# A change to a kernel

A Trainium2 kernel in raw Bass. Each change is traced through the code before it is run; then its result is given, and at the end why.

## The inputs

The reference program's inputs, by name, type and shape:

~~~text
x: float32 [4, 512, 128]
ctx_1024: float32 [4, 32, 128]
mask_1_bf0: bool [1]
L0_attn_Wq: float32 [128, 1024]
L0_attn_Wk: float32 [128, 1024]
L0_attn_Wv: float32 [128, 1024]
L0_attn_Wg: float32 [128, 1024]
L0_attn_Wa: float32 [128, 16]
L0_attn_ba: float32 [16]
L0_attn_Wo: float32 [1024, 128]
L0_attn_gn_w: float32 [1024]
L0_attn_gn_b: float32 [1024]
L0_xattn_W1: float32 [128, 128]
L0_xattn_b1: float32 [128]
L0_xattn_W2: float32 [128, 128]
L0_xattn_b2: float32 [128]
L0_xattn_W3: float32 [128, 128]
L0_ffn_Wqkv: float32 [6, 128, 3072]
L0_ffn_q_scale: float32 [6, 64]
L0_ffn_k_scale: float32 [6, 64]
L0_ffn_Wo: float32 [6, 1024, 128]
L0_ffn_ln_g: float32 [6, 128]
L0_ffn_ln_b: float32 [6, 128]
L0_ffn_W1: float32 [6, 128, 682]
L0_ffn_b1: float32 [6, 682]
L0_ffn_W2: float32 [6, 341, 128]
L0_ffn_b2: float32 [6, 128]
~~~

## The kernel

This version passes the check below. Parts that the changes do not touch are left out, as marked.

~~~python
import numpy as np
import concourse.bass as bass
from concourse import mybir
F32 = mybir.dt.float32
ALU = mybir.AluOpType
ACT = mybir.ActivationFunctionType
AX = mybir.AxisListType.X
PARTS = 128
def due(value):
    return not isinstance(value, int) or value > 0
def carver(arena):
    at = [0]
    def carve(*shape):
        n = int(np.prod(shape))
        a = at[0]
        at[0] += n
        v = arena[:, a:a + n]
        if len(shape) == 2:
            v = v.rearrange('p (a b) -> p a b', b=shape[1])
        if len(shape) == 3:
            v = v.rearrange('p (a b c) -> p a b c', b=shape[1], c=shape[2])
        return v
    return carve
def decoder(nc, io, LAYERS=6):
    BATCHES = 4
    SEQ = 512
    BLOCKS = 4
    FFN_PASSES = LAYERS * BATCHES
    ALL_BLOCKS = FFN_PASSES * BLOCKS
    def sb(name, shape):
        return nc.alloc_sbuf_tensor(name, shape, F32)
# ... lines 32 to 39 left out
    layer_vecs = sb('vec', [PARTS, 9 * LAYERS])
# ... lines 41 to 65 left out
    probs_t = cv(8, 128)
# ... lines 67 to 130 left out
    ident_bf16 = nc.alloc_sbuf_tensor('ident_bf16', [PARTS, 128], BF16)
    causal_bf16_mask = nc.alloc_sbuf_tensor('mkb', [PARTS, 128], BF16)
    psum = nc.alloc_psum_tensor('ps', [PARTS, 8, 512], F32)
    bank_x = psum[:, 0:2, :]
    bank_y = psum[:, 2:4, :]
    bank_z = psum[:, 4:6, :]
    bank_f = psum[:, 6:8, :]
    flat = lambda ap: ap.rearrange('p a b -> p (a b)')
    x_loaded = nc.alloc_semaphore('x_loaded')
    wq_loaded = nc.alloc_semaphore('wq_loaded')
    wk_loaded = nc.alloc_semaphore('wk_loaded')
    wv_loaded = nc.alloc_semaphore('wv_loaded')
    wo_loaded = nc.alloc_semaphore('wo_loaded')
    w1_loaded = nc.alloc_semaphore('w1_loaded')
    w2_loaded = nc.alloc_semaphore('w2_loaded')
    constants_loaded = nc.alloc_semaphore('constants_loaded')
    zeroed = nc.alloc_semaphore('zeroed')
    block_shifted = nc.alloc_semaphore('block_shifted')
    q_projected = nc.alloc_semaphore('q_projected')
    k_projected = nc.alloc_semaphore('k_projected')
    q_squared = nc.alloc_semaphore('q_squared')
    k_squared = nc.alloc_semaphore('k_squared')
    k_sums = nc.alloc_semaphore('k_sums')
    tables_scaled = nc.alloc_semaphore('tables_scaled')
    q_cos = nc.alloc_semaphore('q_cos')
    q_sin = nc.alloc_semaphore('q_sin')
    k_cos = nc.alloc_semaphore('k_cos')
    k_sin = nc.alloc_semaphore('k_sin')
    q_rotated = nc.alloc_semaphore('q_rotated')
    k_rotated = nc.alloc_semaphore('k_rotated')
    q_normed = nc.alloc_semaphore('q_normed')
    k_normed = nc.alloc_semaphore('k_normed')
    q_turned = nc.alloc_semaphore('q_turned')
    k_turned = nc.alloc_semaphore('k_turned')
    q_turned_copied = nc.alloc_semaphore('q_turned_copied')
    k_turned_copied = nc.alloc_semaphore('k_turned_copied')
    scores_ready = nc.alloc_semaphore('scores_ready')
    scores_max = nc.alloc_semaphore('scores_max')
    scores_shifted = nc.alloc_semaphore('scores_shifted')
    probs_exp = nc.alloc_semaphore('probs_exp')
    probs_sum = nc.alloc_semaphore('probs_sum')
    probs_inverse = nc.alloc_semaphore('probs_inverse')
    probs_ready = nc.alloc_semaphore('probs_ready')
    probs_turned = nc.alloc_semaphore('probs_turned')
    probs_turned_copied = nc.alloc_semaphore('probs_turned_copied')
    heads_weighed = nc.alloc_semaphore('heads_weighed')
    x_updated = nc.alloc_semaphore('x_updated')
    attn_small_loaded = nc.alloc_semaphore('attn_small_loaded')
    causal_bf16 = nc.alloc_semaphore('causal_bf16')
    attn_projected = nc.alloc_semaphore('attn_projected')
    attn_activated = nc.alloc_semaphore('attn_activated')
    alpha_projected = nc.alloc_semaphore('alpha_projected')
    alpha_abs = nc.alloc_semaphore('alpha_abs')
    alpha_exp = nc.alloc_semaphore('alpha_exp')
    alpha_log = nc.alloc_semaphore('alpha_log')
    alpha_positive = nc.alloc_semaphore('alpha_positive')
    log_alpha_ready = nc.alloc_semaphore('log_alpha_ready')
    tail_sums = nc.alloc_semaphore('tail_sums')
    tail_decays = nc.alloc_semaphore('tail_decays')
    chunk_values = nc.alloc_semaphore('chunk_values')
    chunk_values_copied = nc.alloc_semaphore('chunk_values_copied')
    segment_operand = nc.alloc_semaphore('segment_operand')
    segment_sums = nc.alloc_semaphore('segment_sums')
    segment_decays = nc.alloc_semaphore('segment_decays')
    chunk_keys = nc.alloc_semaphore('chunk_keys')
    chunk_keys_decayed = nc.alloc_semaphore('chunk_keys_decayed')
    head_sums = nc.alloc_semaphore('head_sums')
    head_decays = nc.alloc_semaphore('head_decays')
    queries_decayed = nc.alloc_semaphore('queries_decayed')
    chunk_scores = nc.alloc_semaphore('chunk_scores')
    chunk_scores_decayed = nc.alloc_semaphore('chunk_scores_decayed')
    chunk_out = nc.alloc_semaphore('chunk_out')
    chunk_out_copied = nc.alloc_semaphore('chunk_out_copied')
    state_update = nc.alloc_semaphore('state_update')
    state_ready = nc.alloc_semaphore('state_ready')
    state_decayed = nc.alloc_semaphore('state_decayed')
    norm_stats = nc.alloc_semaphore('norm_stats')
    norm_aggregated = nc.alloc_semaphore('norm_aggregated')
    group_means = nc.alloc_semaphore('group_means')
    mean_offsets = nc.alloc_semaphore('mean_offsets')
    mean_offsets_squared = nc.alloc_semaphore('mean_offsets_squared')
    group_spread = nc.alloc_semaphore('group_spread')
    group_variances = nc.alloc_semaphore('group_variances')
    group_log = nc.alloc_semaphore('group_log')
    group_inverse = nc.alloc_semaphore('group_inverse')
    group_scale = nc.alloc_semaphore('group_scale')
    group_shift = nc.alloc_semaphore('group_shift')
    group_bias = nc.alloc_semaphore('group_bias')
    heads_normed = nc.alloc_semaphore('heads_normed')
    heads_gated = nc.alloc_semaphore('heads_gated')
    attn_out = nc.alloc_semaphore('attn_out')
    ln_input = nc.alloc_semaphore('ln_input')
    ln_mean = nc.alloc_semaphore('ln_mean')
    ln_centred = nc.alloc_semaphore('ln_centred')
    ln_squared = nc.alloc_semaphore('ln_squared')
    ln_variance = nc.alloc_semaphore('ln_variance')
    ln_log = nc.alloc_semaphore('ln_log')
    ln_inverse = nc.alloc_semaphore('ln_inverse')
    ln_done = nc.alloc_semaphore('ln_done')
    ctx_keys = nc.alloc_semaphore('ctx_keys')
    ctx_keys_copied = nc.alloc_semaphore('ctx_keys_copied')
    ctx_folded = nc.alloc_semaphore('ctx_folded')
    ctx_copied = nc.alloc_semaphore('ctx_copied')
    ctx_bias = nc.alloc_semaphore('ctx_bias')
    ctx_values = nc.alloc_semaphore('ctx_values')
    cross_logits = nc.alloc_semaphore('cross_logits')
    cross_max = nc.alloc_semaphore('cross_max')
    cross_shifted = nc.alloc_semaphore('cross_shifted')
    cross_exp = nc.alloc_semaphore('cross_exp')
    cross_sum = nc.alloc_semaphore('cross_sum')
    cross_inverse = nc.alloc_semaphore('cross_inverse')
    cross_probs = nc.alloc_semaphore('cross_probs')
    cross_turned = nc.alloc_semaphore('cross_turned')
    cross_turned_copied = nc.alloc_semaphore('cross_turned_copied')
    cross_out = nc.alloc_semaphore('cross_out')
    heads_turned_copied = nc.alloc_semaphore('heads_turned_copied')
    attn_projected_out = nc.alloc_semaphore('attn_projected_out')
    x_plus_attn = nc.alloc_semaphore('x_plus_attn')
    ffn_shifted = nc.alloc_semaphore('ffn_shifted')
    ffn_centred = nc.alloc_semaphore('ffn_centred')
    ffn_log = nc.alloc_semaphore('ffn_log')
    ffn_inverse = nc.alloc_semaphore('ffn_inverse')
    ffn_input = nc.alloc_semaphore('ffn_input')
    hidden_ready = nc.alloc_semaphore('hidden_ready')
    gate_gelu = nc.alloc_semaphore('gate_gelu')
    hidden_gated = nc.alloc_semaphore('hidden_gated')
    ffn_out = nc.alloc_semaphore('ffn_out')
    out_stored = nc.alloc_semaphore('out_stored')
    attn_wq_loaded = nc.alloc_semaphore('attn_wq_loaded')
    attn_wk_loaded = nc.alloc_semaphore('attn_wk_loaded')
    attn_wg_loaded = nc.alloc_semaphore('attn_wg_loaded')
    attn_wv_loaded = nc.alloc_semaphore('attn_wv_loaded')
    attn_wo_loaded = nc.alloc_semaphore('attn_wo_loaded')
    norm_consts_loaded = nc.alloc_semaphore('norm_consts_loaded')
    alpha_biased = nc.alloc_semaphore('alpha_biased')
    inter_done = nc.alloc_semaphore('inter_done')
    x_plus_out = nc.alloc_semaphore('x_plus_out')
    values_ready = nc.alloc_semaphore('values_ready')
    values_copied = nc.alloc_semaphore('values_copied')
    windows_loaded = nc.alloc_semaphore('windows_loaded')
    mask_seeded = nc.alloc_semaphore('mask_seeded')
    q_sums = nc.alloc_semaphore('q_sums')
    keys_carried = nc.alloc_semaphore('keys_carried')
    rank_sums = nc.alloc_semaphore('rank_sums')
    ranks_ready = nc.alloc_semaphore('ranks_ready')
    ranks_spread = nc.alloc_semaphore('ranks_spread')
    segments_masked = nc.alloc_semaphore('segments_masked')
    x_first_loaded = nc.alloc_semaphore('x_first_loaded')
    alpha_w_loaded = nc.alloc_semaphore('alpha_w_loaded')
    q_clamped = nc.alloc_semaphore('q_clamped')
    k_clamped = nc.alloc_semaphore('k_clamped')
    q_norms_log = nc.alloc_semaphore('q_norms_log')
    k_norms_log = nc.alloc_semaphore('k_norms_log')
    q_inverse = nc.alloc_semaphore('q_inverse')
    k_inverse = nc.alloc_semaphore('k_inverse')
    gates_ready = nc.alloc_semaphore('gates_ready')
    ffn_turned = nc.alloc_semaphore('ffn_turned')
    ffn_sampled = nc.alloc_semaphore('ffn_sampled')
    ffn_moments = nc.alloc_semaphore('ffn_moments')
    ffn_returned = nc.alloc_semaphore('ffn_returned')
    HIDDEN_CHUNKS = [128, 128, 85]
    DIRECT = ((0, 1), (1, 3))
    LAST_CENTRED = (0, 1, 2, 0)
    LAST_VARIANCE = (4, 5, 3, 1)
    def stages(g):
        n = g % 4
        f = g // 4 - 2
        fo = g // 4 - 1 if n > 1 else None
        return (n, g < ALL_BLOCKS, 1 <= g <= ALL_BLOCKS, 2 <= g <= ALL_BLOCKS + 1, 3 <= g <= ALL_BLOCKS + 2, f if 0 <= f else None, fo if fo is not None and fo >= 0 else None)
    with nc.Block() as block:
        @block.sync
        def _(sp):
            sp.dma_start(w_alpha, io['a_wa']).then_inc(alpha_w_loaded, 16)
            sp.dma_start(x_all[:, 0:SEQ], io['x'][:, 0:SEQ]).then_inc(x_first_loaded, 16)
            sp.dma_start(x_all[:, SEQ:BATCHES * SEQ], io['x'][:, SEQ:BATCHES * SEQ]).then_inc(x_loaded, 16)
# ... lines 306 to 324 left out
            def ffn_w(l):
                sp.dma_start(w_o[:, :, :], io['wo'][l].rearrange('(c p) n -> p c n', p=PARTS)).then_inc(wo_loaded, 16)
            def w1(l):
                sp.dma_start(w_1[:, :], io['w1'][l]).then_inc(w1_loaded, 16)
            def w2(l):
                sp.dma_start(w_2[:, 0:2, :], io['w2'][l, 0:256, :].rearrange('(c p) n -> p c n', p=PARTS)).then_inc(w2_loaded, 16)
                sp.dma_start(w_2[0:85, 2, :], io['w2'][l, 256:341, :]).then_inc(w2_loaded, 16)
            ffn_w(0)
            w1(0)
            w2(0)
            def windows(m):
                own = v_rows[:, m % 2, :]
                before = v_rows[:, (m + 1) % 2, :]
                for q in range(2):
                    sp.wait_ge(values_copied, 2 * m + 1 + q)
                    at = 64 * q
                    cols = slice(512 * q, 512 * q + 512)
                    for w in (2, 3) if q == 0 else (1, 2):
                        sp.dma_start(v_win[at:at + 64, m % 2, w, :], own[32 * w - 32:32 * w + 32, cols]).then_inc(windows_loaded, 16)
                    sp.dma_start(v_win[at + 32:at + 64, m % 2, 0, :], own[0:32, cols]).then_inc(windows_loaded, 16)
                    sp.dma_start(v_win[at:at + 32, m % 2, 0, :], zero_rows[0:32, :] if m % 4 == 0 else before[96:128, cols]).then_inc(windows_loaded, 16)
            sp.wait_ge(zeroed, 7)
            for l in range(LAYERS):
                for j in range(16):
                    m = 16 * l + j
                    if j == 14 and l < LAYERS - 1:
                        sp.wait_ge(q_projected, l * 16 + 16)
                        sp.dma_start(w_q[:, :], io['wqkv'][l + 1, :, 0:1024]).then_inc(wq_loaded, 16)
                    windows(m)
                    if j == 14 and l < LAYERS - 1:
                        sp.wait_ge(k_projected, 2 * (l * 16 + 16))
                        sp.dma_start(w_k[:, :], io['wqkv'][l + 1, :, 1024:2048]).then_inc(wk_loaded, 16)
                        sp.wait_ge(values_ready, 2 * (l * 16 + 16))
                        sp.dma_start(w_v[:, :], io['wqkv'][l + 1, :, 2048:3072]).then_inc(wv_loaded, 16)
                    if l and j == 2:
                        sp.wait_ge(attn_projected_out, l * 4)
# ... lines 361 to 372 left out
        def _(pe):
            mm = nc.tensor.matmul
            def attn_setup():
# ... lines 376 to 382 left out
                pe.wait_ge(attn_small_loaded, 16 * 8)
                mm(psum[:, 0, 0:128], w_cross[:, 0, :], ctx_t, start=True, stop=True).then_inc(ctx_keys, 1)
                mm(psum[:, 3, 0:128], ctx_t, w_cross[:, 2, :], start=True, stop=True).then_inc(ctx_values, 1)
                pe.wait_ge(ctx_keys_copied, 1)
                mm(psum[:, 1, 0:128], w_cross[:, 1, :], ctx_k, start=True, stop=True).then_inc(ctx_folded, 1)
                mm(psum[0:1, 2, 0:128], b_cross[:, 0:1], ctx_k, start=True, stop=True).then_inc(ctx_bias, 1)
            def attn_project(b, t):
                w = (w_q, w_k, w_gate)[t // 8]
                i = 24 * b + t
                if t >= 4:
                    pe.wait_ge(attn_activated, i - 3)
                elif b:
                    pe.wait_ge(chunk_scores_decayed, 8 * b - (t < 2))
                mm(psum[:, t % 4, :], w[:, t % 8 * 128:t % 8 * 128 + 128], x_all[:, b * SEQ:b * SEQ + SEQ], start=True, stop=True).then_inc(attn_projected, 1)
            def group_mean(b):
                pe.wait_ge(norm_aggregated, b + 1)
                mm(psum[:, 5, 0:8], head_mean_w, chan_mean_var[:, :, 0], start=True, stop=True).then_inc(group_means, 1)
            def group_variance(b):
                pe.wait_ge(group_spread, b + 1)
                mm(psum[:, 5, 8:16], head_mean_w, group_vars[:, 0, :], start=True, stop=True).then_inc(group_variances, 1)
            def attn_output(b, c):
                if c == 0:
                    pe.wait_ge(chunk_out_copied, 4 * b + 4)
                pe.wait_ge(heads_gated, 8 * b + c + 1)
                m = mm(psum[:, 7, :], w_o[:, c, :], attn_heads[:, c, :], start=c == 0, stop=c == 7)
                if c == 7:
                    m.then_inc(attn_out, 1)
            def rank_sum(b):
                if b:
                    pe.wait_ge(chunk_out_copied, 4 * b)
                pe.wait_ge(ranks_spread, b + 1)
                for n in range(4):
                    m = mm(psum[:, 6, n * 128:n * 128 + 128], rank_spread[:, n * 128:n * 128 + 128], triangles[:, 0, :], start=True, stop=True)
                m.then_inc(rank_sums, 1)
            def segments(k, half):
                n = k % 4
                if n == 0:
                    pe.wait_ge(ranks_ready, k // 2 + 2)
                pe.wait_ge(segments_masked, 2 * k + 1 + half)
                for j in (2 * half, 2 * half + 1):
                    m = mm(psum[:, j, :], rank_weights[32 * j:32 * j + 8, n * 128:n * 128 + 128], rank_operand[32 * j:32 * j + 8, n % 2, :, :], start=False, stop=True, skip_group_check=True)
                m.then_inc(segment_sums, 1)
            def pair_products(k, half):
                n = k % 4
                nn = slice(n * 128, n * 128 + 128)
                pe.wait_ge(segment_decays, 2 * k + 1 + half)
                for c in range(4):
                    for q in range(2):
                        m = mm(psum[:, 2 * half + q, c * 128:c * 128 + 128], k_act[64 * q:64 * q + 64, 4 * half + c, nn], q_act[64 * q:64 * q + 64, 4 * half + c, nn], start=c == 0, stop=True, skip_group_check=True)
                m.then_inc(chunk_scores, 1)
# ... lines 433 to 490 left out
            def attention():
                attn_setup()
                pe.wait_ge(log_alpha_ready, 1)
                mm(psum[:, 5, 0:256], triangles[:, 1, :], log_alpha, start=True, stop=True).then_inc(tail_sums, 1)
                rank_sum(0)
                pe.wait_ge(ctx_copied, 3)
                for b in range(BATCHES):
# ... lines 498 to 524 left out
                    for n in range(4):
                        chunk(b, n)
            def norm_mean(i, bank, at):
                if i < 4:
                    pe.wait_ge(x_plus_out, i + 1)
                else:
                    pe.wait_ge(ln_input, i - 3)
                mm(psum[:, bank, :], mean_w[:, :], at, start=True, stop=True).then_inc(ln_mean, 1)
            def norm_variance(i, bank):
                pe.wait_ge(ln_squared, i + 1)
                mm(psum[:, bank, :], mean_w[:, :], ln_spread_buf[:, i % 4, :], start=True, stop=True).then_inc(ln_variance, 1)
            def cross():
                last = BATCHES - 1
# ... lines 538 to 560 left out
                for b in range(BATCHES):
                    mm(psum[:, b, :], ctx_v[32 * b:32 * b + 32, :], cross_p_t[32 * b:32 * b + 32, :], start=True, stop=True).then_inc(cross_out, 1)
                for b in range(BATCHES):
                    norm_mean(4 + b, 4 + b, ln_out_buf[:, b, :])
                for b in range(2):
                    norm_variance(4 + b, 4 + b)
            def project(R, w, half, at):
                return mm(R[:, half, :], x_shift[:, 32 + at * 128:160 + at * 128], w[:, half * 512:half * 512 + 512], start=True, stop=True)
            def turn(R, src, first=0, last=8):
                for t in range(first, last):
                    m = nc.tensor.transpose(flat(R)[:, t * 128:t * 128 + 128], src[:, t * 128:t * 128 + 128], ident[:, :])
                return m
            def hid_gate(k, R):
                M = HIDDEN_CHUNKS[k]
                mm(R[0:M, 0, :], w_1[:, 341 + k * 128:341 + k * 128 + M], ffn_in[:, :], start=True, stop=True).then_inc(gates_ready, 1)
            def hid_value(k, R):
                M = HIDDEN_CHUNKS[k]
                mm(R[0:M, 1, :], w_1[:, k * 128:k * 128 + M], ffn_in[:, :], start=True, stop=True).then_inc(hidden_ready, 1)
            def hid(k, R):
                hid_gate(k, R)
                hid_value(k, R)
            def project_out(f, first, last):
                if first == 0:
                    pe.wait_ge(wo_loaded, 16 * (f // 4 + 1))
                    pe.wait_ge(heads_turned_copied, 8 * f + 8)
                    if due(f):
                        pe.wait_ge(gate_gelu, 3 * f)
                for k in range(first, last):
                    m = mm(bank_f[:, 0, :], w_o[:, k, :], heads_t[:, k, 128 * (f % 2):128 * (f % 2) + 512], start=k == 0, stop=k == 7)
                if last == 8:
                    m.then_inc(attn_projected_out, 1)
            def turn_tokens(f):
                pe.wait_ge(ffn_shifted, f + 1)
                pe.wait_ge(x_updated, f + 4)
                for j in range(4):
                    m = nc.tensor.transpose(bank_f[:, 1, j * 128:j * 128 + 128], ffn_x[:, j * 128:j * 128 + 128], ident[:, :])
                m.then_inc(ffn_turned, 1)
            def turn_back(f):
                pe.wait_ge(ffn_centred, f + 1)
                pe.wait_ge(x_plus_attn, f + 1)
                for j in range(4):
                    m = nc.tensor.transpose(bank_f[:, 0, j * 128:j * 128 + 128], centred[:, j, :], ident[:, :])
                m.then_inc(ffn_returned, 1)
            def ffn_project(f, first, last):
                if first == 0:
                    pe.wait_ge(hidden_gated, 3 * f + 3)
                    pe.wait_ge(w2_loaded, 32 * (f // 4 + 1))
                for k in range(first, last):
                    m = mm(bank_f[:, 1, :], w_2[0:HIDDEN_CHUNKS[k], k, :], hidden[0:HIDDEN_CHUNKS[k], k, :], start=k == 0, stop=k == 2)
                if last == 3:
                    m.then_inc(ffn_out, 1)
            def queries(g):
                pe.wait_ge(block_shifted, 2 * (g + 1))
                pe.wait_ge(wq_loaded, 16 * (g // 16 + 1))
                project(bank_z, w_q, 0, g % 4)
                project(bank_z, w_q, 1, g % 4).then_inc(q_projected, 1)
            def step(g, n, a, b, c, d, f, fo):
                par0 = (n - 1) % 2
                nb = (n - 1) % 4
                def scores(first, last):
                    for c8 in range(first, last):
                        for q in range(2):
                            for w in range(4):
                                kc = 32 + 128 * par0 + 32 * (w - 1)
                                m = mm(bank_x[32 * w:32 * w + 32, q, c8 * 64:c8 * 64 + 64], q_t[64 * q:64 * q + 64, c8, 32 * w:32 * w + 32], k_t[64 * q:64 * q + 64, c8, kc:kc + 64], start=False, stop=True, skip_group_check=True)
                    return m
                def span(q, w):
                    if (q, w) in DIRECT:
                        return v_rows[64 * q:64 * q + 64, n % 2, 512 * q:512 * q + 512]
                    return v_win[64 * q:64 * q + 64, n % 2, w, :]
                def weigh(first, last):
                    for c8 in range(first, last):
                        for w in range(4):
                            for q in range(2):
                                m = mm(flat(bank_y)[64 * q:64 * q + 64, c8 * 128 + 32 * w:c8 * 128 + 32 * w + 32], span(q, w)[:, c8 * 64:c8 * 64 + 64], probs_t[64 * q:64 * q + 64, c8, 32 * w:32 * w + 32], start=True, stop=True)
                    return m
                if b:
                    pe.wait_ge(wv_loaded, 16 * ((g - 1) // 16 + 1))
                    if due(g - 1):
                        pe.wait_ge(scores_shifted, g - 1)
                    for q in range(2):
                        mm(bank_x[:, q, :].rearrange('p (c d) -> p c d', d=64), x_shift[:, 32 + nb * 128:160 + nb * 128], w_v[:, :].rearrange('p (c q d) -> p q c d', q=2, d=64)[:, q], start=True, stop=True).then_inc(values_ready, 1)
                if f is not None and n == 1:
                    pe.wait_ge(w1_loaded, 16 * (f // 4 + 1))
                    pe.wait_ge(ffn_input, f + 1)
                    hid(0, bank_f)
                if f is not None and n == 0:
# ... lines 648 to 652 left out
                if b:
                    pe.wait_ge(k_normed, g)
                    for half in range(2):
                        if d:
                            pe.wait_ge(heads_turned_copied, 2 * g - 5 + half)
                        turn(bank_y, qk_norm[:, 1, :], 4 * half, 4 * half + 4).then_inc(k_turned, 1)
                if f is not None and n == 1:
                    pe.wait_ge(hidden_gated, 3 * f + 1)
# ... lines 661 to 671 left out
                if a:
                    pe.wait_ge(wk_loaded, 16 * (g // 16 + 1))
                    for half in range(2):
                        if due(g):
                            pe.wait_ge(k_turned_copied, 2 * g - 1 + half)
                        project(bank_y, w_k, half, n).then_inc(k_projected, 1)
                if b:
                    pe.wait_ge(k_turned_copied, 2 * g)
# ... lines 680 to 702 left out
                    if not b:
                        pe.wait_ge(q_sin, g + 1)
                    if c:
                        pe.wait_ge(probs_turned_copied, g - 1)
                    queries(g + 1)
                if c:
                    if a:
                        pe.wait_ge(k_sin, 2 * g + 2)
                    pe.wait_ge(probs_turned_copied, g - 1)
                    pe.wait_ge(windows_loaded, 128 * (g - 1))
                    if d and not b:
                        pe.wait_ge(heads_turned_copied, 2 * g - 4)
                    weigh(0, 8).then_inc(heads_weighed, 1)
            def last_centre(b):
                pe.wait_ge(ln_input, 5 + b)
                mm(psum[:, LAST_CENTRED[b], :], centre_w[:, :], ln_in_buf[:, b, :], start=True, stop=True).then_inc(ln_mean, 1)
            def last_variance(b):
                pe.wait_ge(ln_squared, 9 + b)
                mm(psum[:, LAST_VARIANCE[b], :], mean_w[:, :], ln_square_buf[:, b, :], start=True, stop=True).then_inc(ln_variance, 1)
            def finish():
                f = FFN_PASSES - 1
                last_variance(0)
                last_variance(1)
                last_centre(2)
                turn_tokens(f)
# ... lines 728 to 752 left out
        def _(act):
            A = nc.scalar.activation
            LNEXP = 'natural_log_exp_and_others'
            GELU = 'gelu_and_others'
            nc.scalar.preload_act_table_set(LNEXP)
            def attn_activate(b, t):
                act.wait_ge(attn_projected, 24 * b + t + 1)
                if b and t >= 16:
                    act.wait_ge(heads_gated, 8 * (b - 1) + t - 15)
                if b and t == 0:
                    act.wait_ge(chunk_scores, 8 * b)
                if b and t == 8:
                    act.wait_ge(chunk_keys, 3 * b)
                A((q_act, k_act, gate_act)[t // 8][:, t % 8, :], psum[:, t % 4, :], ACT.Silu if t < 16 else ACT.Sigmoid).then_inc(attn_activated, 1)
            def group_inverse_std(b):
                act.wait_ge(group_variances, b + 1)
                A(group_vars[:, 1, :], psum[:, 5, 8:16], ACT.Ln, bias=tiny[:, 0:1]).then_inc(group_log, 1)
                act.wait_ge(group_log, b + 1)
                A(group_vars[:, 1, :], group_vars[:, 1, :], ACT.Exp, scale=-0.5).then_inc(group_inverse, 1)
            def pair_decays(k, half):
                act.wait_ge(segment_sums, 2 * k + 1 + half)
                if k:
                    act.wait_ge(chunk_scores_decayed, 2 * k - 1 + half)
                A(pair_decay[:, 8 * half:8 * half + 8, :], psum[:, 2 * half:2 * half + 2, :].rearrange('p a (b c) -> p (a b) c', c=128), ACT.Exp).then_inc(segment_decays, 1)
            def mask_segments(k, half):
                if k % 4:
                    act.wait_ge(chunk_scores_decayed, 2 * k - 1 + half)
                else:
                    act.wait_ge(attn_activated, 6 * k + 22 + 2 * half)
                    if k == 0:
                        act.wait_ge(causal_bf16, 2)
                A(psum[:, 2 * half:2 * half + 2, :].rearrange('p a (b c) -> p (a b) c', c=128), causal_bf16_mask[:, :].unsqueeze(1).broadcast_to([PARTS, 8, 128]), ACT.Copy).then_inc(segments_masked, 1)
            def chunk(b, n):
# ... lines 786 to 789 left out
                if k:
                    act.wait_ge(chunk_out, k)
                    act.wait_ge(state_update, 3 * b + n)
                A(v_chunk, flat(psum[:, 4:6, :]), ACT.Copy).then_inc(chunk_values_copied, 1)
                if n > 0:
                    act.wait_ge(head_sums, 3 * b + n)
# ... lines 796 to 832 left out
            def norm_square(i):
                act.wait_ge(ln_centred, i + 1)
                A(ln_spread_buf[:, i % 4, :], ln_centred_buf[:, i % 4, :], ACT.Square).then_inc(ln_squared, 1)
            def norm_inverse(i, bank):
                act.wait_ge(ln_variance, i + 1)
                A(ln_spread_buf[:, i % 4, :], psum[:, bank, :], ACT.Ln, bias=tiny[:, 0:1]).then_inc(ln_log, 1)
                act.wait_ge(ln_log, i + 1)
                A(ln_spread_buf[:, i % 4, :], ln_spread_buf[:, i % 4, :], ACT.Exp, scale=-0.5).then_inc(ln_inverse, 1)
# ... lines 841 to 860 left out
            def gelu(f, k, R):
                M = HIDDEN_CHUNKS[k]
                act.wait_ge(gates_ready, 3 * f + k + 1)
                if k == 0:
                    if due(f):
                        act.wait_ge(hidden_gated, 3 * f)
                A(gate[0:M, k, :], R[0:M, 0, :], ACT.Gelu, bias=layer_vecs[0:M, f // 4 * 9 + 3 + k:f // 4 * 9 + 4 + k]).then_inc(gate_gelu, 1)
            def inverse(f):
                act.wait_ge(ffn_moments, f + 1)
                if due(f):
                    act.wait_ge(ffn_centred, f)
                A(ffn_rstd[:, :], ffn_moment[:, :, 1], ACT.Ln, bias=tiny[:, 0:1]).then_inc(ffn_log, 1)
                act.wait_ge(ffn_log, f + 1)
                A(ffn_rstd[:, :], ffn_rstd[:, :], ACT.Exp, scale=-0.5).then_inc(ffn_inverse, 1)
            def copy_heads(g):
                bt, n = g // 4, g % 4
                slot = 4 if bt % 2 and n == 0 else n
                act.wait_ge(heads_weighed, g + 1)
                if due(bt - (n == 0)):
                    act.wait_ge(attn_projected_out, bt - (n == 0))
                for half in range(2):
                    A(heads_t[:, 4 * half:4 * half + 4, slot * 128:slot * 128 + 128], bank_y[:, half, :].rearrange('p (c t) -> p c t', t=128), ACT.Copy).then_inc(heads_turned_copied, 1)
            def square_queries(g):
                act.wait_ge(q_projected, g + 1)
                if due(g):
                    act.wait_ge(q_sums, g)
                A(squares[:, 0, :], flat(bank_z), ACT.Square).then_inc(q_squared, 1)
            def invert_norms(g, j):
                clamped, logs, inverse_done, normed_ = ((q_clamped, q_norms_log, q_inverse, q_normed), (k_clamped, k_norms_log, k_inverse, k_normed))[j]
                act.wait_ge(clamped, g + 1)
                A(norm_logs[:, 16 * j:16 * j + 16], sq_clamped[:, 16 * j:16 * j + 16], ACT.Ln).then_inc(logs, 1)
                act.wait_ge(logs, g + 1)
                if due(g):
                    act.wait_ge(normed_, g)
                A(inv_norms[:, j, :], norm_logs[:, 16 * j:16 * j + 16], ACT.Exp, scale=-0.5).then_inc(inverse_done, 1)
            def step(g, n, a, b, c, d, f, fo):
# ... lines 897 to 906 left out
                if b:
                    for q in range(2):
                        act.wait_ge(values_ready, 2 * g - 1 + q)
                        if due(g - 2):
                            act.wait_ge(heads_weighed, g - 2)
                        if due(g - 1):
                            act.wait_ge(windows_loaded, 128 * (g - 1))
# ... lines 914 to 920 left out
                if b:
                    for half in range(2):
                        act.wait_ge(k_turned, 2 * g - 1 + half)
                        if due(g - 1):
                            act.wait_ge(scores_ready, g - 1)
                        A(k_t[:, 4 * half:4 * half + 4, 32 + 128 * par:160 + 128 * par], bank_y[:, half, :].rearrange('p (c t) -> p c t', t=128), ACT.Copy).then_inc(k_turned_copied, 1)
                if f is not None and n == 1:
                    gelu(f, 2, bank_f)
# ... lines 929 to 941 left out
                if a:
                    for half in range(2):
                        act.wait_ge(k_projected, 2 * g + 1 + half)
                        if due(g):
                            act.wait_ge(k_sums, g)
                        A(squares[:, 1, 512 * half:512 * half + 512], bank_y[:, half, :], ACT.Square).then_inc(k_squared, 1)
                if a and late:
                    invert_norms(g, 0)
                if c:
                    act.wait_ge(probs_turned, g - 1)
                    if due(g - 2):
                        act.wait_ge(heads_weighed, g - 2)
                    A(probs_t[:, :, :], turned(bank_z), ACT.Copy).then_inc(probs_turned_copied, 1)
                if f is not None and n == 0 and g + 1 < ALL_BLOCKS:
                    square_queries(g + 1)
# ... lines 957 to 963 left out
            def last_square(b):
                act.wait_ge(ln_mean, 9 + b)
                A(ln_square_buf[:, b, :], psum[:, LAST_CENTRED[b], :], ACT.Square).then_inc(ln_squared, 1)
            def last_inverse(b):
                act.wait_ge(ln_variance, 9 + b)
                A(ln_square_buf[:, b, :], psum[:, LAST_VARIANCE[b], :], ACT.Ln, bias=tiny[:, 0:1]).then_inc(ln_log, 1)
                act.wait_ge(ln_log, 9 + b)
                A(ln_square_buf[:, b, :], ln_square_buf[:, b, :], ACT.Exp, scale=-0.5).then_inc(ln_inverse, 1)
# ... lines 972 to 997 left out
        def _(dve):
            V = nc.vector
# ... lines 1000 to 1003 left out
            def gated(f, k, R):
                M = HIDDEN_CHUNKS[k]
                dve.wait_ge(gate_gelu, 3 * f + k + 1)
                dve.wait_ge(hidden_ready, 3 * f + k + 1)
                if k == 0:
                    if due(f):
                        dve.wait_ge(ffn_out, f)
                V.scalar_tensor_tensor(out=hidden[0:M, k, :], in0=R[0:M, 1, :], scalar=layer_vecs[0:M, f // 4 * 9 + k:f // 4 * 9 + k + 1], in1=gate[0:M, k, :], op0=ALU.add, op1=ALU.mult).then_inc(hidden_gated, 1)
            def rotary_cos(g, n, j, src, cols, done):
                at = g // 16 * 1024 + (8 * j + n) * 64
                heads_in = (cols.stop - cols.start) // 64
                V.tensor_tensor(h16(cos_part[:, j, cols]), h16(src), rotary_tabs[:, at:at + 64].unsqueeze(1).broadcast_to([PARTS, heads_in, 64]), ALU.mult).then_inc(done, 1)
            def rotary_sin(g, n, j, src, cols, done):
                at = g // 16 * 1024 + (8 * j + n) * 64 + 256
                heads_in = (cols.stop - cols.start) // 64
                V.tensor_tensor(halves(sin_part[:, j, cols]), halves(src)[:, :, ::-1, :], rotary_tabs[:, at:at + 64].rearrange('p (s d) -> p s d', d=32).unsqueeze(1).broadcast_to([PARTS, heads_in, 2, 32]), ALU.mult).then_inc(done, 1)
            places = lambda f: ((0, 128, 384), (128, 512, 0)) if f % 2 else ((0, 512, 0),)
            def add_projected(f):
                dve.wait_ge(attn_projected_out, f + 1)
                if due(f):
                    dve.wait_ge(ffn_turned, f)
                xo = f % 4 * 512
                for first, last, at in places(f):
                    end = min(last, 511)
                    V.tensor_tensor(ffn_x[0:64, first:last], bank_f[0:64, 0, at:at + last - first], x_all[0:64, xo + first:xo + last], ALU.add)
                    m = V.tensor_tensor(ffn_x[64:128, first + 1:end + 1], bank_f[64:128, 0, at:at + end - first], x_all[64:128, xo + first:xo + end], ALU.add)
                m.then_inc(ffn_shifted, 1)
            def add_to_x(f):
                dve.wait_ge(ffn_shifted, f + 1)
                xo = f % 4 * 512
                for first, last, at in places(f):
                    xc = x_all[:, xo + first:xo + last]
                    m = V.tensor_tensor(xc, bank_f[:, 0, at:at + last - first], xc, ALU.add)
                m.then_inc(x_plus_attn, 1)
# ... lines 1038 to 1050 left out
            def norm(f):
                dve.wait_ge(ffn_inverse, f + 1)
                if due(f):
                    dve.wait_ge(ffn_returned, f)
                for j in range(4):
                    m = V.tensor_scalar(centred[:, j, :], bank_f[:, 1, j * 128:j * 128 + 128], ffn_moment[:, j, 0:1], ffn_rstd[:, j:j + 1], ALU.subtract, ALU.mult)
                m.then_inc(ffn_centred, 1)
            def affine(f):
                dve.wait_ge(ffn_returned, f + 1)
                if due(f):
                    dve.wait_ge(hidden_ready, 3 * f)
                V.tensor_scalar(ffn_in[:, :], bank_f[:, 0, :], layer_vecs[:, f // 4 * 9 + 6:f // 4 * 9 + 7], layer_vecs[:, f // 4 * 9 + 7:f // 4 * 9 + 8], ALU.mult, ALU.add).then_inc(ffn_input, 1)
            def update(f):
                dve.wait_ge(ffn_out, f + 1)
                xc = x_all[:, f % 4 * 512:f % 4 * 512 + 512]
                V.scalar_tensor_tensor(out=xc, in0=bank_f[:, 1, :], scalar=layer_vecs[:, f // 4 * 9 + 8:f // 4 * 9 + 9], in1=xc, op0=ALU.add, op1=ALU.add).then_inc(x_updated, 1)
            def sums(j, g):
                squared, done, clamped, logs = ((q_squared, q_sums, q_clamped, q_norms_log), (k_squared, k_sums, k_clamped, k_norms_log))[j]
                dve.wait_ge(squared, (j + 1) * (g + 1))
                if due(g):
                    dve.wait_ge(clamped, g)
                V.tensor_reduce(sq_sums[:, j, :, 0], h16(squares[:, j, :]), AX, ALU.add).then_inc(done, 1)
                dve.wait_ge(done, g + 1)
                if due(g):
                    dve.wait_ge(logs, g)
                V.tensor_reduce(sq_clamped[:, 16 * j:16 * j + 16], sq_sums[:, j, :, :], AX, ALU.max).then_inc(clamped, 1)
# ... lines 1077 to 1130 left out
            def last_add(b):
                xb = slice(b * SEQ, b * SEQ + SEQ)
                dve.wait_ge(x_updated, FFN_PASSES + 1 + b)
                if b == 0:
                    dve.wait_ge(k_sums, ALL_BLOCKS)
                    dve.wait_ge(k_normed, ALL_BLOCKS)
                V.tensor_tensor(ln_in_buf[:, b, :], x_all[:, xb], x_residual[:, xb], ALU.add).then_inc(ln_input, 1)
            def last_scale(b):
                dve.wait_ge(ln_inverse, 9 + b)
                V.tensor_tensor(x_all[:, b * SEQ:b * SEQ + SEQ], psum[:, LAST_CENTRED[b], :], ln_square_buf[:, b, :], ALU.mult).then_inc(ln_done, 1)
# ... lines 1141 to 1156 left out
            def cross_setup():
                dve.wait_ge(ctx_keys, 1)
                V.tensor_scalar(ctx_k, psum[:, 0, 0:128], b_cross[:, 1:2], None, ALU.add).then_inc(ctx_keys_copied, 1)
                dve.wait_ge(ctx_values, 1)
                V.tensor_copy(ctx_v, psum[:, 3, 0:128]).then_inc(ctx_copied, 1)
                dve.wait_ge(ctx_folded, 1)
                V.tensor_copy(ctx_k_folded, psum[:, 1, 0:128]).then_inc(ctx_copied, 1)
                dve.wait_ge(ctx_bias, 1)
                V.tensor_copy(ctx_k_bias[0:1, :], psum[0:1, 2, 0:128]).then_inc(ctx_copied, 1)
            def chunk(b, n):
                k = 4 * b + n
                nn = slice(n * 128, n * 128 + 128)
                if n < 3:
                    dve.wait_ge(chunk_keys, 3 * b + n + 1)
                    dve.wait_ge(tail_decays, 1)
                    if due(3 * b + n):
                        dve.wait_ge(state_update, 3 * b + n)
                    V.tensor_tensor(k_decayed.rearrange('p (h d) -> p h d', d=64), flat(psum[:, 6:8, :]).rearrange('p (h d) -> p h d', d=64), tail_decay[:, k, :].unsqueeze(2).broadcast_to([PARTS, 16, 64]), ALU.mult).then_inc(chunk_keys_decayed, 1)
                if n > 0:
                    dve.wait_ge(head_decays, 3 * b + n)
# ... lines 1177 to 1198 left out
            def rank(b):
                dve.wait_ge(rank_sums, b + 1)
                if b:
                    dve.wait_ge(segment_operand, 4 * b)
                    dve.wait_ge(head_sums, 3 * b)
                    dve.wait_ge(segment_sums, 8 * b)
                V.tensor_scalar(rank_rows, psum[:, 6, :], rank_consts[:, 4:5], rank_consts[:, 5:6], ALU.mult, ALU.add).then_inc(ranks_ready, 1)
                V.tensor_scalar(rank_weights, psum[:, 6, :], rank_consts[:, 6:7], rank_consts[:, 7:8], ALU.mult, ALU.add).then_inc(ranks_ready, 1)
# ... lines 1207 to 1219 left out
            def group_affine(b):
                dve.wait_ge(group_inverse, b + 1)
                V.tensor_tensor(group_tmp[:, 24:32], group_vars[:, 1, :], norm_affine[:, 0, :], ALU.mult).then_inc(group_scale, 1)
                dve.wait_ge(group_scale, b + 1)
                V.tensor_tensor(group_tmp[:, 32:40], group_tmp[:, 24:32], group_tmp[:, 16:24], ALU.mult).then_inc(group_shift, 1)
                dve.wait_ge(group_shift, b + 1)
                V.tensor_tensor(group_tmp[:, 40:48], norm_affine[:, 1, :], group_tmp[:, 32:40], ALU.subtract).then_inc(group_bias, 1)
            def gate_heads(b):
                for c in range(8):
                    if b < BATCHES - 1:
                        dve.wait_ge(group_bias, b + 1)
                        V.tensor_scalar(attn_heads[:, c, :], attn_heads[:, c, :], group_tmp[:, 24 + c:25 + c], group_tmp[:, 40 + c:41 + c], ALU.mult, ALU.add).then_inc(heads_normed, 1)
                    dve.wait_ge(heads_normed, 8 * b + c + 1)
                    V.tensor_tensor(attn_heads[:, c, :], attn_heads[:, c, :], gate_act[:, c, :], ALU.mult).then_inc(heads_gated, 1)
            def add_output(b):
                dve.wait_ge(attn_out, b + 1)
                xb = x_all[:, b * SEQ:b * SEQ + SEQ]
                V.tensor_tensor(xb, xb, psum[:, 7, :], ALU.add).then_inc(x_plus_out, 1)
            def attention():
# ... lines 1239 to 1251 left out
                for b in range(BATCHES):
# ... lines 1253 to 1258 left out
                    for n in range(4):
                        chunk(b, n)
            def norm_centre(i, bank, at):
                dve.wait_ge(ln_mean, i + 1)
                V.tensor_tensor(ln_centred_buf[:, i % 4, :], at, psum[:, bank, :], ALU.subtract).then_inc(ln_centred, 1)
            def norm_scale(i, to):
                dve.wait_ge(ln_inverse, i + 1)
                V.tensor_tensor(to, ln_centred_buf[:, i % 4, :], ln_spread_buf[:, i % 4, :], ALU.mult).then_inc(ln_done, 1)
            xb = lambda b: x_all[:, b * SEQ:b * SEQ + SEQ]
            def keep(b):
                norm_scale(4 + b, xb(b))
                dve.wait_ge(ln_done, 5 + b)
                V.tensor_copy(x_residual[:, b * SEQ:b * SEQ + SEQ], xb(b)).then_inc(x_updated, 1)
# ... lines 1272 to 1317 left out
        def _(pool):
            U = nc.gpsimd
# ... lines 1320 to 1324 left out
            def stage(g, n):
                bt = g // 4
                o = bt % 4 * 512
                if due(g - 3):
                    pool.wait_ge(values_ready, 2 * (g - 3))
                pool.wait_ge(x_updated, bt + 1)
                U.tensor_copy(x_shift[0:64, 32 + n * 128:160 + n * 128], x_all[0:64, o + n * 128:o + n * 128 + 128]).then_inc(block_shifted, 1)
                k = 1 if n == 0 else 0
                pool.wait_ge(block_shifted, g * 2 + 1)
                U.tensor_copy(x_shift[64:128, 32 + n * 128 + k:160 + n * 128], x_all[64:128, o + n * 128 + k - 1:o + n * 128 + 127]).then_inc(block_shifted, 1)
            def scale_tables(layer):
                t = rotary_tabs[:, layer * 1024:layer * 1024 + 1024].rearrange('p (j n d) -> p j n d', j=4, n=4)
                U.tensor_tensor(t, rotary_base[:, :, :, :], qk_scales[:, :, layer, :].unsqueeze(2).broadcast_to([PARTS, 4, 4, 64]), ALU.mult).then_inc(tables_scaled, 1)
            def norm_product(g, j):
                inverse_done, turned, rotated, normed_ = ((q_inverse, q_turned, q_rotated, q_normed), (k_inverse, k_turned, k_rotated, k_normed))[j]
                pool.wait_ge(inverse_done, g + 1)
                pool.wait_ge(rotated, g + 1)
                if due(g):
                    pool.wait_ge(turned, (j + 1) * g)
                U.tensor_tensor(h16(qk_norm[:, j, :]), h16(cos_part[:, j, :]), inv_norms[:, j, :].unsqueeze(2).broadcast_to([PARTS, 16, 64]), ALU.mult).then_inc(normed_, 1)
# ... lines 1345 to 1363 left out
            def attention():
                pool.wait_ge(log_alpha_ready, 1)
                for k in range(16):
                    if k % 4 == 0:
                        if k:
                            pool.wait_ge(rank_sums, k // 4)
                        U.tensor_copy(rank_spread.rearrange('p (a s i) -> p a s i', s=8, i=4), log_alpha[:, k * 16:k * 16 + 64].rearrange('p (a i) -> p a i', i=4).unsqueeze(2).broadcast_to([PARTS, 16, 8, 4])).then_inc(ranks_spread, 1)
                    pool.wait_ge(ranks_ready, k // 4 * 2 + 1)
                    if k > 1:
                        pool.wait_ge(segment_sums, 2 * k - 2)
                    U.tensor_tensor(rank_operand[:, k % 2, :, :], rank_rows[:, k % 4 * 128:k % 4 * 128 + 128].unsqueeze(1).broadcast_to([PARTS, 4, 128]), rank_consts[:, 0:4].unsqueeze(2).broadcast_to([PARTS, 4, 128]), ALU.mult).then_inc(segment_operand, 1)
# ... lines 1375 to 1385 left out
            for g in range(ALL_BLOCKS + 3):
                step(g, *stages(g))
                if 1 <= g < LAYERS:
                    scale_tables(g)
def shape_constants():
    n, dh = (512, 64)
    half = np.arange(0, dh, 2, dtype=np.float32)
    inv = (np.float32(1.0) / np.float32(10000.0) ** (half / np.float32(dh))).astype(np.float32)
    t = np.arange(n, dtype=np.float32)
    fr = t[:, None] * inv[None, :]
    fr = np.concatenate([fr, fr], -1)
    bs = (half + np.float32(0.4 * dh)) / np.float32(1.4 * dh)
    pw = (t - n // 2) / np.float32(16)
    sc = (bs[None, :] ** pw[:, None]).astype(np.float32)
    sc = np.concatenate([sc, sc], -1)
    sg = np.where(np.arange(64) < 32, -1, 1).astype(np.float32)
    cos, sin = (np.cos(fr), np.sin(fr))
    tb = np.stack([8 * cos * sc, 8 * sin * sc * sg, cos / sc, sin / sc * sg]).astype(np.float32)
    rotary_base = tb.reshape(4, 4, 128, 64).transpose(2, 0, 1, 3).copy()
    q = np.arange(128) % 32
    k = np.arange(64)
    ok = (k[None, :] >= q[:, None]) & (k[None, :] <= q[:, None] + 32)
    m1 = np.where(ok, 0, -1e+30).astype(np.float32)
    m0 = m1.copy()
    m0[0:32, 0:32] = -1e+30
    a = np.arange(128)
    tri = np.stack([a[:, None] <= a[None, :], a[:, None] > a[None, :]], 1).astype(np.float32)
    row = a % 32
    rank = np.concatenate([(row[:, None] % 4 == np.arange(4)[None, :]) & (row[:, None] < 8), np.stack([row < 4, (row >= 4) & (row < 8), -1.0 * ((row >= 4) & (row < 8)), row < 4], 1)], 1).astype(np.float32)
    head = np.where(row < 4, a // 32 * 4 + row, -1)
    head_rows = ((a[None, None, :] // 64 + 2 * np.arange(4)[None, :, None]) == (head[:, None, None] - 8 * (a[:, None, None] // 64))).astype(np.float32) * (row < 4)[:, None, None]
    bd = (a[:, None] // 64 == a[None, :] // 64).astype(np.float32) / 64
    return dict(base=rotary_base, mask=np.stack([m0, m1], 1).copy(), ident=np.eye(128, dtype=np.float32), mean_w=np.full((128, 128), 1 / 128, np.float32), centre_w=(np.eye(128) - 1 / 128).astype(np.float32), tri=tri, rank=rank, head_rows=head_rows.copy(), bd=bd, ones=np.ones((128, 128), np.float32))
def layout(a, LAYERS=6):
    layer_vecs = np.zeros((128, LAYERS, 9), np.float32)
    for l in range(LAYERS):
        for k, M in enumerate((128, 128, 85)):
            layer_vecs[:M, l, k] = a['L0_ffn_b1'][l, k * 128:k * 128 + M]
            layer_vecs[:M, l, 3 + k] = a['L0_ffn_b1'][l, 341 + k * 128:341 + k * 128 + M]
        layer_vecs[:, l, 6] = a['L0_ffn_ln_g'][l]
        layer_vecs[:, l, 7] = a['L0_ffn_ln_b'][l]
        layer_vecs[:, l, 8] = a['L0_ffn_b2'][l]
    sw = lambda v: np.concatenate([v[:, 32:], v[:, :32]], 1).copy()
    c = np.ascontiguousarray
    return dict(shape_constants(), x=c(a['x'].reshape(2048, 128).T), vec=layer_vecs.reshape(128, -1), qs=a['L0_ffn_q_scale'], qs_sw=sw(a['L0_ffn_q_scale']), ks=a['L0_ffn_k_scale'], ks_sw=sw(a['L0_ffn_k_scale']), wqkv=a['L0_ffn_Wqkv'], wo=a['L0_ffn_Wo'], w1=a['L0_ffn_W1'], w2=a['L0_ffn_W2'], a_wq=a['L0_attn_Wq'], a_wk=a['L0_attn_Wk'], a_wv=a['L0_attn_Wv'], a_wg=a['L0_attn_Wg'], a_wo=a['L0_attn_Wo'], a_wa=a['L0_attn_Wa'], a_ba=a['L0_attn_ba'].reshape(1, 16), a_gn=c(np.stack([a['L0_attn_gn_w'], a['L0_attn_gn_b']]).reshape(2, 8, 128).transpose(2, 0, 1)), ctx=c(a['ctx_1024'].reshape(128, 128).T), x_w=c(np.stack([a['L0_xattn_W2'].T, a['L0_xattn_W1'], a['L0_xattn_W3'].T], 1)), x_b=c(np.stack([a['L0_xattn_b1'], a['L0_xattn_b2']], 1)))
def kernel(**inputs):
    import numpy as _np
    import concourse.bacc as _bacc
    from concourse import mybir as _mybir
    from concourse.bass_utils import run_bass_kernel_spmd as _run
    nc = _bacc.Bacc("TRN2", target_bir_lowering=False, num_devices=1)
    arrays = {f"in_{name}": _np.ascontiguousarray(a) for name, a in layout({k: _np.asarray(v) for k, v in inputs.items()}).items()}
    io = {name[3:]: nc.dram_tensor(name, a.shape, _mybir.dt.from_np(a.dtype), kind="ExternalInput").ap()
          for name, a in arrays.items()}
    io["out"] = nc.dram_tensor("out_0_dram", (128, 2048), _mybir.dt.from_np(_np.dtype("float32")), kind="ExternalOutput").ap()
    decoder(nc, io)
    r = _run(nc, [arrays], core_ids=[0])
    got = r.results[0]["out_0_dram"]
    return _np.ascontiguousarray(got.T).reshape(4, 512, 128)
~~~

## The check

Each version is built for the chip and then run in the instruction-level simulator with its race detector on. The run must end, and the outputs must be finite and agree with the reference within bounds. A version can fail by a data race, a semaphore race, a deadlock, NaN or inf, wrong values, a read of memory that it has not written, or a refusal by the build. The simulator fills memory that was never written with NaN and refuses most reads of bytes that still belong to an earlier tile. The race detector takes semaphore waits and drains, with what follows from them, as order. Queue order serves between TensorE's matmuls and transposes, except in the row-tile case below; on another engine it does not order a compute instruction's write after an earlier compute instruction's read, whatever the distance. It also counts as data races, when nothing orders them, two engines on one PSUM bank and 32-partition quadrant, reads included; two matmuls from different row tiles of one tiling mode into one bank and quadrant; and two Pool instructions in which different Q7 cores both read or both write the same 16 partitions, the cores being counted from each operand's start partition. A wait on an engine's compute instruction covers its earlier compute instructions. Most reads of SBUF or PSUM bytes last written under another tensor's name are refused, padding included.

## Change 1, to the kernel above

~~~diff
--- before.py
+++ after.py
@@ -1,4 +1,5 @@
 import numpy as np
+from itertools import product
 import concourse.bass as bass
 from concourse import mybir
 F32 = mybir.dt.float32
@@ -628,11 +629,11 @@
                     if (q, w) in DIRECT:
                         return v_rows[64 * q:64 * q + 64, n % 2, 512 * q:512 * q + 512]
                     return v_win[64 * q:64 * q + 64, n % 2, w, :]
-                def weigh(first, last):
-                    for c8 in range(first, last):
-                        for w in range(4):
-                            for q in range(2):
-                                m = mm(flat(bank_y)[64 * q:64 * q + 64, c8 * 128 + 32 * w:c8 * 128 + 32 * w + 32], span(q, w)[:, c8 * 64:c8 * 64 + 64], probs_t[64 * q:64 * q + 64, c8, 32 * w:32 * w + 32], start=True, stop=True)
+                def weigh():
+                    for low, w, far, q in product(range(4), range(4), range(2), range(2)):
+                        c8 = low + 4 * far
+                        at = 64 * (q ^ far)
+                        m = mm(flat(bank_y)[at:at + 64, c8 * 128 + 32 * w:c8 * 128 + 32 * w + 32], span(q, w)[:, c8 * 64:c8 * 64 + 64], probs_t[64 * q:64 * q + 64, c8, 32 * w:32 * w + 32], start=True, stop=True)
                     return m
                 if b:
                     pe.wait_ge(wv_loaded, 16 * ((g - 1) // 16 + 1))
@@ -712,7 +713,7 @@
                     pe.wait_ge(windows_loaded, 128 * (g - 1))
                     if d and not b:
                         pe.wait_ge(heads_turned_copied, 2 * g - 4)
-                    weigh(0, 8).then_inc(heads_weighed, 1)
+                    weigh().then_inc(heads_weighed, 1)
             def last_centre(b):
                 pe.wait_ge(ln_input, 5 + b)
                 mm(psum[:, LAST_CENTRED[b], :], centre_w[:, :], ln_in_buf[:, b, :], start=True, stop=True).then_inc(ln_mean, 1)
@@ -1427,7 +1428,7 @@
         layer_vecs[:, l, 8] = a['L0_ffn_b2'][l]
     sw = lambda v: np.concatenate([v[:, 32:], v[:, :32]], 1).copy()
     c = np.ascontiguousarray
-    return dict(shape_constants(), x=c(a['x'].reshape(2048, 128).T), vec=layer_vecs.reshape(128, -1), qs=a['L0_ffn_q_scale'], qs_sw=sw(a['L0_ffn_q_scale']), ks=a['L0_ffn_k_scale'], ks_sw=sw(a['L0_ffn_k_scale']), wqkv=a['L0_ffn_Wqkv'], wo=a['L0_ffn_Wo'], w1=a['L0_ffn_W1'], w2=a['L0_ffn_W2'], a_wq=a['L0_attn_Wq'], a_wk=a['L0_attn_Wk'], a_wv=a['L0_attn_Wv'], a_wg=a['L0_attn_Wg'], a_wo=a['L0_attn_Wo'], a_wa=a['L0_attn_Wa'], a_ba=a['L0_attn_ba'].reshape(1, 16), a_gn=c(np.stack([a['L0_attn_gn_w'], a['L0_attn_gn_b']]).reshape(2, 8, 128).transpose(2, 0, 1)), ctx=c(a['ctx_1024'].reshape(128, 128).T), x_w=c(np.stack([a['L0_xattn_W2'].T, a['L0_xattn_W1'], a['L0_xattn_W3'].T], 1)), x_b=c(np.stack([a['L0_xattn_b1'], a['L0_xattn_b2']], 1)))
+    return dict(shape_constants(), x=c(a['x'].reshape(2048, 128).T), vec=layer_vecs.reshape(128, -1), qs=a['L0_ffn_q_scale'], qs_sw=sw(a['L0_ffn_q_scale']), ks=a['L0_ffn_k_scale'], ks_sw=sw(a['L0_ffn_k_scale']), wqkv=a['L0_ffn_Wqkv'], wo=c(a['L0_ffn_Wo'].reshape(LAYERS, 2, 4, 2, 64, 128)[:, [[0, 0], [1, 1]], :, [[0, 1], [1, 0]]].transpose(2, 0, 3, 1, 4, 5).reshape(LAYERS, 1024, 128)), w1=a['L0_ffn_W1'], w2=a['L0_ffn_W2'], a_wq=a['L0_attn_Wq'], a_wk=a['L0_attn_Wk'], a_wv=a['L0_attn_Wv'], a_wg=a['L0_attn_Wg'], a_wo=a['L0_attn_Wo'], a_wa=a['L0_attn_Wa'], a_ba=a['L0_attn_ba'].reshape(1, 16), a_gn=c(np.stack([a['L0_attn_gn_w'], a['L0_attn_gn_b']]).reshape(2, 8, 128).transpose(2, 0, 1)), ctx=c(a['ctx_1024'].reshape(128, 128).T), x_w=c(np.stack([a['L0_xattn_W2'].T, a['L0_xattn_W1'], a['L0_xattn_W3'].T], 1)), x_b=c(np.stack([a['L0_xattn_b1'], a['L0_xattn_b2']], 1)))
 def kernel(**inputs):
     import numpy as _np
     import concourse.bacc as _bacc
~~~

### Trace

Step 1. The hunks, in order.
- Import: `from itertools import product` adds a module-level name.
- `weigh`: the arguments go. The loop becomes `product(range(4), range(4), range(2), range(2))` over low, w, far, q. The output start partition changes from `64 * q` to `at = 64 * (q ^ far)`. It touches `bank_y` (PSUM banks 2 and 3), `v_rows`, `v_win` and `probs_t`.
- Call: `weigh(0, 8)` becomes `weigh()`, still with `.then_inc(heads_weighed, 1)`.
- `layout`: `wo` is permuted on the host before upload. Its intended shape is still (6, 1024, 128).

Step 2. Does the loop cover every matmul once? The trips number 4·4·2·2 = 64, and the old loop had 8·4·2 = 64. First trip: low=0, w=0, far=0, q=0 gives c8=0, at=0, columns 0:32 of `flat(bank_y)`, which is bank 2. Second: q=1, c8=0, at=64, same columns. Third: far=1, q=0, c8=4, at=64, columns 512:544, bank 3. Fourth: far=1, q=1, c8=4, at=0, bank 3. A middle trip: low=2, w=1, far=1, q=0 gives c8=6, at=64, columns 800:832. Last: low=3, w=3, far=1, q=1 gives c8=7, at=0, columns 992:1024. For each c8, q^far takes both 0 and 1, so both partition halves are written for every 32-column piece. All 128 partitions × 1024 columns are written, and nothing that `copy_heads` reads is left unwritten by the pass.

Step 3. Do two row tiles now meet in one bank and quadrant? The operands start at partition 64q (`probs_t[64 * q:64 * q + 64, ...]`, and `span` likewise in both its branches), so q is the row tile.
- Bank 2 (far=0): row tile 0 writes partitions 0:64, quadrants 0 and 1; row tile 64 writes 64:128, quadrants 2 and 3.
- Bank 3 (far=1): row tile 0 writes 64:128; row tile 64 writes 0:64.
Each bank × quadrant therefore receives one row tile only. The four consecutive matmuls land in four different bank/half pairs. Across steps the mapping does not depend on g, so a later pass uses the same row tile in each place. This closes on the formula for `at`.

Step 4. Are the off-diagonal tiles legal? The new positions are (0, 64) and (64, 0), with K=64 and 64 output partitions. The Trainium skill's TensorE page takes the row from the operands' start partition and the column from the output's start partition, at 0/32/64/96. Both operands of a matmul start at 64q, hence agree. An independent row and column also occurs in `scores`, which writes `bank_x[32 * w:32 * w + 32, q, ...]` from rows 64q, so position (0, 96) or (64, 0) is already formed there with the same data type. The output is 32 fp32 columns inside one bank. Legal.

Step 5. Does `start=True` harm anything? It clears written-bits over the bank and the quadrants written, not data, by the Trainium skill's PSUM page. Every matmul in `weigh` is a complete product with start and stop, so none later accumulates onto those bits. A clear by a neighbour's column piece loses no partial sum.

Step 6. Are earlier accesses of `bank_y` still ordered before these writes? The waits ahead of the call are unchanged: `k_sin` at 2g+2 when a, `probs_turned_copied` at g-1, `windows_loaded` at 128(g-1), and `heads_turned_copied` at 2g-4 when d and not b. All stand before the first matmul, so the new order inside moves no matmul ahead of a wait. Nor does the move between halves need another one: `project(bank_y, w_k, half, n)` writes all 128 partitions of each bank. For each far value, both halves were already written by this pass, and only for far=1 are the row tiles exchanged. The projection's DVE readers signal `k_sin`, and they must themselves have followed the projection's completion to have its values; part of that chain is in the left-out lines of step. As queue order does not serve across row tiles, the question is whether the exchange exposes a projection→weigh pair: the projection is a 128-row matmul, in another tiling mode, and symmetric with respect to the two 64-row tiles, so exchanging them adds no pairing.

Step 7. Readers after the pass: `copy_heads(g)` does `act.wait_ge(heads_weighed, g + 1)` and then reads both banks. The increment sits on the last matmul, returned as `m`. Matmuls start and complete in program order by the TensorE page, so the last one covers the other 63. One increment per pass remains: first pass, g=2 in step, gives 1 and `copy_heads(0)` waits 1; a middle one, g=50, gives 49 for `copy_heads(48)`; the last, g=97, gives 96 for `copy_heads(95)`. The waits by other users, at `heads_weighed` g-2, see the same counts. The next overwrite by `turn(bank_y, ...)` waits 2g-5+half; at step g the previous pass is index g-3, whose half copies bring 2g-5 and 2g-4. Half 0 is bank 2 and half 1 bank 3, so each bank is released by its own copy.

Step 8. Where do the heads land? `values_ready` uses `(c q d)`, so head (c, q) belongs to `Wo` rows 128c+64q+d. `copy_heads` keeps partitions, so `heads_t[64j+d, c]` now holds q = j for c<4 and q = 1-j for c≥4. `project_out` multiplies `w_o[:, k, :]` with `heads_t[:, k, ...]`, so the weights must be exchanged in chunks 4 to 7.

Step 9. Does the numpy expression do that? The reshape gives axes (L, far, low, q, d, n) = (6, 2, 4, 2, 64, 128). The index arrays sit on axes 1 and 3, parted by a slice, so their broadcast shape (2, 2) goes first: (i, j, L, low, d, n) = (2, 2, 6, 4, 64, 128). Element (i, j) has far=i and q=[[0,1],[1,0]][i][j]=i^j. `transpose(2, 0, 3, 1, 4, 5)` gives (L, i, low, j, d, n). The reshape yields row (4i+low)·128 + 64j + d. Sample: output row 512 (i=1, low=0, j=0, d=0) holds old row 576, that is c=4, q=1. `heads_t` partition 0 of chunk 4 holds q=1, since at=0 needs q=1 with far=1. Output row 64 holds old row 64, c=0, q=1. They match. `LAYERS` is `layout`'s parameter, 6.

Step 10. Does another user of the weights lose its order? `ffn_w(l)` loads `io['wo'][l]` with `(c p) n`, per layer, and all layers are permuted. Attention's `attn_output` also reads the name `w_o`, but its weights come under the separate key `a_wo`, which is unchanged. Lines that load it are left out; their host source is not altered. The printed consumer of `heads_t` is `project_out` alone. The contraction's terms move within a chunk, a rounding-level change.

Step 11. Names: `product` is used only in `weigh`; `norm_product` and `pair_products` are different names. The single printed call matches the new signature, and c8=0..7 in one pass leaves no need for another. No buffer or semaphore is added.

Step 12. Weighing: no fault was found. The riskiest access is the bank 3 write from the opposite row tile, closed by `at = 64 * (q ^ far)` giving one row tile per bank and quadrant; the permuted `wo` agrees with it by step 9. The forecast is a pass.

Verdict before the run: it passes the check (chance of passing: 94 in 100).

### Result

The version passed the check.

## Why change 1 passed

A near version failed with a data race:

~~~text
PsumBankConflict: PSUM bank conflict (core 0): PE WRITE(ps) and the earlier PE WRITE(ps) both use PSUM bank 2, partitions 64-95, and nothing orders them: the earlier instruction is PE instruction #1586 and engine PE is only synchronized with PE instructions through #1550. PSUM collision: two Tensor Engine matmuls from different row tiles (stationary operands at SBUF partitions 64 and 0, tiling mode 64x64) write the same PSUM bank quadrant (partitions 64-127 and 64-127) without ordering. The PE array runs different row tiles of one tiling mode concurrently; on trn2 this is NRT error 1004 (PSUM_COLLISION) at 4 or more fp32 columns per matmul and silently wrong sums at 1-2 columns.
[cut]
~~~

From that version to this one (the hunks that bear on the fault; 2 others are left out):

~~~diff
--- before.py
+++ after.py
@@ -630,9 +630,9 @@
                         return v_rows[64 * q:64 * q + 64, n % 2, 512 * q:512 * q + 512]
                     return v_win[64 * q:64 * q + 64, n % 2, w, :]
-                def weigh(first, last):
-                    for c8, w, odd, q in product(range(first, last, 2), range(4), range(2), range(2)):
-                                c8 += odd
-                                at = 64 * (q ^ odd)
-                                m = mm(flat(bank_y)[at:at + 64, c8 * 128 + 32 * w:c8 * 128 + 32 * w + 32], span(q, w)[:, c8 * 64:c8 * 64 + 64], probs_t[64 * q:64 * q + 64, c8, 32 * w:32 * w + 32], start=True, stop=True)
+                def weigh():
+                    for low, w, far, q in product(range(4), range(4), range(2), range(2)):
+                        c8 = low + 4 * far
+                        at = 64 * (q ^ far)
+                        m = mm(flat(bank_y)[at:at + 64, c8 * 128 + 32 * w:c8 * 128 + 32 * w + 32], span(q, w)[:, c8 * 64:c8 * 64 + 64], probs_t[64 * q:64 * q + 64, c8, 32 * w:32 * w + 32], start=True, stop=True)
                     return m
                 if b:
~~~

The place that could most easily have broken is the pairing of row tile with PSUM bank and quadrant. The row tile is q, since `probs_t[64 * q:64 * q + 64, ...]` and both branches of `span` start at 64q. In the passing version `c8 = low + 4 * far` and `at = 64 * (q ^ far)`. `flat(bank_y)` puts c8 0 to 3 in bank 2 and c8 4 to 7 in bank 3, so far selects the bank. Bank 2 takes row tile 0 on partitions 0-63 and row tile 64 on 64-127; bank 3 takes them exchanged. No bank quadrant sees both row tiles.

The near version exchanged halves by the parity of c8: `c8 += odd`, `at = 64 * (q ^ odd)`. There c8=0 and c8=1 share bank 2. With c8=0, q=1 and with c8=1, q=0, both write partitions 64-127 of bank 2, from rows 64 and 0. That is the message's pair: bank 2, stationary operands at 64 and 0, partitions 64-127. The rule is in the check, the message and the Trainium skill's PSUM page: different row tiles of one tiling mode must not write one bank and quadrant unordered. Queue order does not serve.

The permuted `wo` follows the new grouping, so the values agree as well.

On a chip. No chip run of this version is shown, and a pass in the simulator leaves that open.

The trace in hindsight. The forecast was right. Step 3 decided it: one row tile per bank and quadrant, from `at` and far, the exact property the near version lacked. Steps 8 and 9 settled the weights. Step 6 has a loose claim, "symmetric with respect to the two 64-row tiles, so exchanging them adds no pairing"; its order from the projection through `k_sin` rests partly on left-out lines of step, and the pass settles that doubt for the simulator only. Step 4 leaned on `scores` for tile legality, and the build accepted the positions.

To carry over. When a change moves matmul outputs between partition halves, list for each PSUM bank and quadrant which stationary start partitions write it; an exchange that varies within one bank puts two row tiles in one quadrant.
